# A change to a kernel

A Trainium2 kernel in raw Bass for eight cores. Each change is traced through the code before it is run; then its result is given, and at the end why.

## The inputs

From the reference program:

~~~python
kernel_name = 'mk_seq_postln_d1_jaxref_2048_489fbf'
def setup_inputs(seed: int = 0):
    np.random.seed(seed)
    _w = jnp.asarray
    def _L0_attn_setup():
        import jax, jax.numpy as jnp
        import numpy as np
        B, S, H = (4, 2048, 2048)
        key = jax.random.key(seed)
        k1, k2, k3 = jax.random.split(key, 3)
        xav_qkv = float(np.sqrt(6.0 / (H + 3 * H)))
        xav_out = float(np.sqrt(6.0 / (H + H)))
        return {'hidden_states': jax.random.normal(k1, (B, S, H), dtype=jnp.float32), 'w_qkv': jax.random.uniform(k2, (3 * H, H), minval=-xav_qkv, maxval=xav_qkv, dtype=jnp.float32), 'b_qkv': jnp.zeros((3 * H,), dtype=jnp.float32), 'w_out': jax.random.uniform(k3, (H, H), minval=-xav_out, maxval=xav_out, dtype=jnp.float32), 'b_out': jnp.zeros((H,), dtype=jnp.float32)}
    _L0_attn_in = _L0_attn_setup()
    def _L0_ffn_setup():
        import jax, jax.numpy as jnp
        import numpy as np
        B, S, D, H = (8, 4096, 2048, 5120)
        def ternarize_weight(w):
            abs_mean = jnp.maximum(jnp.mean(jnp.abs(w)), 1e-05)
            thr = 0.7 * abs_mean
            one = jnp.ones((), dtype=w.dtype)
            q = jnp.where(w > thr, one, jnp.where(w < -thr, -one, jnp.zeros((), dtype=w.dtype)))
            return w + jax.lax.stop_gradient(q * abs_mean - w)
        key = jax.random.key(seed)
        k1, k2, k3 = jax.random.split(key, 3)
        x = jax.random.normal(k1, (B, S, D), dtype=jnp.float32)
        w_fc = jax.random.normal(k2, (H, D), dtype=jnp.float32) / np.sqrt(D).astype(np.float32)
        w_proj = jax.random.normal(k3, (D, H), dtype=jnp.float32) / np.sqrt(H).astype(np.float32)
        return {'x': x, 'w_fc': w_fc, 'w_proj': w_proj}
    _L0_ffn_in = _L0_ffn_setup()
    _d = {
        "L0_attn_hidden_states": _L0_attn_in["hidden_states"],
        "L0_attn_w_qkv": _L0_attn_in["w_qkv"],
        "L0_attn_b_qkv": _L0_attn_in["b_qkv"],
        "L0_attn_w_out": _L0_attn_in["w_out"],
        "L0_attn_b_out": _L0_attn_in["b_out"],
        "L0_ffn_w_fc": _L0_ffn_in["w_fc"],
        "L0_ffn_w_proj": _L0_ffn_in["w_proj"],
    }
    _x0 = _d["L0_attn_hidden_states"]
    _d["L0_attn_hidden_states"] = jax.random.normal(jax.random.fold_in(jax.random.key(seed), 1), (8, 2048, 2048), dtype=_x0.dtype)
    del _x0
    return _d
~~~

## The kernel

This version passes the check below. Parts that the changes do not touch are left out, as marked.

~~~python
import contextlib
import numpy as np
import concourse.bass as bass
import concourse.mybir as mybir
from concourse.bass_utils import run_bass_kernel_spmd
# ... lines 6 to 11 stand in the diff
KB = 1024
ENGINES = ("sync", "gpsimd", "scalar", "vector", "tensor")
ENGSEM = {"vector": "sV", "scalar": "sA", "gpsimd": "sG", "tensor": "sP"}
ORDER = (1, 6, 7, 5, 2, 3, 4)
BANK = {1: 0, 2: 0, 6: 1, 5: 1, 3: 1, 7: 2, 4: 2}
# ... lines 17 to 19 left out
TERN_B = {1: 0, 2: 2, 3: 3, 5: 4, 6: 5, 7: 6, 4: 7}
# ... lines 21 to 23 left out
class Prog:
    def __init__(self, nc):
        self.nc = nc
        self.queue = {e: [] for e in ENGINES}
        self.total = {}
    def op(self, eng, fn, waits=(), mark=True):
        tok = None
        waits = list(waits)
        if mark:
            sem = ENGSEM[eng]
            n = self.total.get(sem, 0)
            if eng != "tensor" and n > 1:
                waits.append((sem, n - 1))
            self.total[sem] = n + 1
            tok = (sem, n + 1)
        self.queue[eng].append((fn, [t for t in waits if t is not None],
                                (tok[0], 1) if mark else None))
        return tok
    def dma(self, eng, out, in_, sem, waits=()):
        self.total[sem] = self.total.get(sem, 0) + 16
        self.queue[eng].append((lambda e: e.dma_start(out=out, in_=in_),
                                [t for t in waits if t is not None], (sem, 16)))
        return (sem, self.total[sem])
    def finalize(self):
        nc = self.nc
        handles = {}
        with contextlib.ExitStack() as stack:
            for name in self.total:
                handles[name] = stack.enter_context(nc.semaphore(name))
            with nc.Block() as block:
                def make(eng_name):
                    def run(eng):
                        passed = {}
                        for fn, waits, inc in self.queue[eng_name]:
                            for sem, v in waits:
                                if passed.get(sem, 0) < v:
                                    eng.wait_ge(handles[sem], v)
                                    passed[sem] = v
                            ins = fn(eng)
                            if inc is not None:
                                ins.then_inc(handles[inc[0]], inc[1])
# ... lines 65 to 70 left out
def build_core():
    nc = bass.Bass("TRN2", target_bir_lowering=False)
    def ext(name, shape):
        return nc.dram_tensor(name, shape, F32, kind="ExternalInput").ap()
    xt_in = ext("xt", [2, 8, 128, 2048])
    x_in = ext("x", [2048, 2048])
# ... lines 77 to 81 left out
    bout_in = ext("bout", [128, 2048])
    out_hbm = nc.dram_tensor("out", [2048, 2048], F32, kind="ExternalOutput").ap()
    def scratch(name, shape, dt=BF16):
        return nc.dram_tensor(name, shape, dt).ap()
    xs = scratch("xs", [7, 128, 8192])
    qs = scratch("qs", [2, 7, 128, 8192])
    ks = scratch("ks", [2, 2, 7, 128, 4096])
    vs = scratch("vs", [2, 2, 7, 128, 4096])
    wos = scratch("wos", [2, 7, 128, 8192])
# ... lines 91 to 102 stand in the diff
    def region(name, off, size):
        assert off + size <= AREA, (name, off)
# ... lines 105 to 111 stand in the diff
            if r_off <= off and off + n * size <= r_off + r_size:
                part = ap[:, (off - r_off) // 2:(off - r_off + n * size) // 2]
                return part if dt == BF16 else part.bitcast(dt)
        raise AssertionError((off, n))
# ... lines 116 to 122 left out
    RINV, RS1, NMR1, RS2, NMR2, MV = 0, 16, 32, 48, 64, 80
    CEPS, CABS, CMEAN, CTHR, CNTHR, CS, MCOL = 82, 83, 85, 87, 89, 91, 92
    def col(c, n=1):
        return st[:, c:c + n]
# ... lines 127 to 131 left out
    STG0 = 176 * KB
# ... lines 133 to 143 left out
    pb = [nc.alloc_psum_tensor("pb%d" % i, [128, 512], F32).ap() for i in range(8)]
    P = Prog(nc)
    P.op("gpsimd", lambda e: e.memset(idn, 0.0))
    t_idn = P.op("gpsimd", lambda e: e.affine_select(
        out=idn, in_=idn, compare_op=AL.not_equal, fill=1.0, base=0,
        pattern=[[-1, 128]], channel_multiplier=1), waits=[("sG", P.total["sG"])])
# ... lines 150 to 154 left out
    def stage_take(n=1):
        i = stage_pos[0]
        if n == 2 and i % 2:
            i = (i + 1) % 8
        stage_pos[0] = (i + n) % 8
        free = [t for k in range(i, i + n) for t in stage_free[k]]
        return i, free
    def stage_store(i, n, outs_ins, waits, held=()):
        toks = None
        for out, in_ in outs_ins:
            toks = P.dma("gpsimd", out, in_, "dG%d" % i, waits=waits)
        for k in range(i, i + n):
            stage_free[k] = [toks] + list(held)
        return toks
    def all_stages():
        return [t for free in stage_free for t in free]
    def engines_now():
        return [(x, P.total[x]) for x in ("sV", "sA", "sG")]
    ready = {}
    done = set()
    def stored(key, tok):
        have = ready.setdefault(key, {})
        have[tok[0]] = max(have.get(tok[0], 0), tok[1])
    def when(key):
        assert key in done, key
# ... lines 180 to 192 stand in the diff
            def commit(t):
                stored(key, stage_store(i, 1, store_aps(p, at(raw, 2 * width, BF16)), [t]))
            return vh, vl, free, commit
        return place
    def pieces(src, toks, kind, place, buf, split=False):
        (s11, s12, s21, s22), (t11, t12, t21, t22) = src, toks
        us = 0.69 if buf[0].shape[1] == 512 else 0.43
        def arith(out, a, b, op, waits):
            return P.op("vector", lambda e: e.tensor_tensor(out, a, b, op=op), waits=waits)
# ... lines 202 to 208 stand in the diff
            ap, vh, vl, t, commit = h
            t = P.op("vector", lambda e: e.tensor_tensor(vl, ap, vh, op=AL.subtract), waits=[t])
            commit(t)
            return t
        b1, b3, b2, b4 = buf
# ... lines 214 to 259 left out
        return aps
    def to_a_tokens(dst, kt):
        def aps(p, sl):
# ... lines 263 to 271 stand in the diff
    srcp_pos = [0]
    class Task:
        def __init__(self, keys, src, body, src_wait=None, load_eng="gpsimd"):
# ... lines 275 to 278 left out
        def load(self):
            if self.loaded is None:
                i = srcp_pos[0]
                srcp_pos[0] ^= 1
                waits = list(srcp_free[i])
                if self.src_wait is not None:
                    waits += when(self.src_wait)
                tok = P.dma(self.load_eng, srcp[i], self.src, "d%s%d" % (self.load_eng, i), waits=waits)
# ... lines 287 to 291 left out
    tasks = []
# ... lines 293 to 295 left out
    def task_step():
        t = tasks[0]
        if t.gen is None:
            t.start()
            if len(tasks) > 1 and tasks[1].loaded is None and (
                    tasks[1].src_wait is None or tasks[1].src_wait in done):
                if srcp_free[srcp_pos[0]] is not None:
                    tasks[1].load()
        try:
            return next(t.gen)
        except StopIteration as e:
            srcp_free[t.loaded[0]] = e.value
            tasks.pop(0)
            for k in t.keys:
                done.add(k)
            return 0.0
# ... lines 312 to 319 left out
        while key not in done:
# ... lines 321 to 328 left out
    def prep_task(kind, src, key, store_aps, last, eng="gpsimd"):
# ... lines 330 to 335 left out
    def abs_task(src, c, key):
        def body(i, tok):
            t = P.op("scalar", lambda e: e.activation(
                srcp[i], srcp[i], AF.Abs, accum_out=absacc[:, c:c + 1]), waits=[tok])
# ... lines 340 to 345 left out
    thr_tok = [None, None]
    def tern_stats(w):
# ... lines 348 to 350 left out
        def part2():
            t1 = P.op("tensor", lambda e: e.matmul(
                pb[7][:, 0:1], ones, col(CABS + w), start=True, stop=True),
                waits=[t, t_const] + misc_free[1])
            t2 = P.op("vector", lambda e: e.tensor_scalar(
                col(CMEAN + w), pb[7][:, 0:1], INV_N, EPS, op0=AL.mult, op1=AL.max), waits=[t1])
            misc_free[1] = [t2]
            P.op("vector", lambda e: e.tensor_single_scalar(
                col(CTHR + w), col(CMEAN + w), 0.7, op=AL.mult), waits=[t2])
            t3 = P.op("vector", lambda e: e.tensor_single_scalar(
                col(CNTHR + w), col(CMEAN + w), -0.7, op=AL.mult), waits=[t2])
            thr_tok[w] = t3
            if w == 1:
                t4 = P.op("vector", lambda e: e.tensor_tensor(
                    col(CS), col(CMEAN), col(CMEAN), op=AL.mult), waits=[t2])
                t5 = P.op("vector", lambda e: e.tensor_tensor(
                    col(CS), col(CS), col(CMEAN + 1), op=AL.mult), waits=[t4])
                thr_tok[1] = t5
# ... lines 369 to 387 stand in the diff
                t4 = arith(s2, s1, q11, AL.subtract, [t3])
                t5 = arith(s4, q12, s2, AL.subtract, [t4])
            else:
                t3 = arith(s1, q12, q11, AL.subtract, [t2] + fb)
# ... lines 392 to 400 stand in the diff
        d = fcs[quad][:, :, kg * 512:(kg + 1) * 512]
        return tern_task(0, wfc_in[quad, kg], ("fc", quad), "A",
                         (d[0:4].rearrange("r p c -> p r c"), d[4:8].rearrange("r p c -> p r c")),
                         kg == 3)
    def tern_pr(db, kt):
        d = prs[db][:, :, kt * 512:(kt + 1) * 512]
        return tern_task(1, wpr_in[db, kt], ("pr", db), "B",
                         (d[0:4].rearrange("r p c -> p r c"), d[4:8].rearrange("r p c -> p r c")),
                         kt == 19)
# ... lines 410 to 459 left out
        t2 = P.op("vector", lambda e: e.reciprocal(col(RINV + 8 * qb, 8), pb[6][:, 0:8]), waits=[t])
# ... lines 461 to 481 left out
        toks = []
# ... lines 483 to 494 left out
    bslots16 = {p: B0 + 16 * KB * i for i, p in enumerate(ORDER)}
# ... lines 496 to 498 left out
    bank_ok = {}
# ... lines 500 to 538 left out
        bank_ok[(g, 0)] = [s["c11"]]
    def to_operand(kind, key, place, bias_of=None):
        def run(p, g, tok):
            c = srce[g]
            bias = bias_of(g) if bias_of else None
            cadd(p, g, tok, c, bias)
            if p == 2:
                c11_copy(g, tok, c, bias)
            if p == 4:
                s = state[g]
                toks = [s["c11"], s["c12"], s["c21"], s["c22"]]
                o = (0, 1, 2, 3) if kind == "B" else (0, 2, 1, 3)
                t = run_all(pieces([c[i] for i in o], [toks[i] for i in o], kind,
                                   stage_place(kind, 512, BF16, key, place(g)), sums))
                srce_free[g] = [t, (ENGSEM["scalar"], P.total["sA"])]
        return run
    def to_scores(qb, kt_of, first):
        def run(p, g, tok):
# ... lines 557 to 560 left out
            if p == 4:
# ... lines 562 to 566 left out
                if first and g == 0:
                    m = P.op("vector", lambda e: e.tensor_tensor(
                        rm[qb], a[:, 0:1024], a[:, 1024:2048], op=AL.max), waits=toks + rm_guard)
                else:
                    m = P.op("vector", lambda e: e.tensor_tensor(
                        rm[qb], rm[qb], a[:, 0:1024], op=AL.max), waits=toks + [rm_tok[qb]])
# ... lines 573 to 577 left out
    yt = [[at(SRCP0 + 4 * KB * (2 * g + i), 1024, F32) for i in range(2)] for g in range(2)]
    yt_free = [[[], []], [[], []]]
    bout_t = at(SUM0 + 4 * KB, 1024, F32)
    bout_tok = [None]
    bn_tok = {}
    def stats(rt, chunk, ap, tok):
        bn_tok[rt] = P.op("vector", lambda e: e.bn_stats(
            bn[:, 24 * rt + 6 * chunk:24 * rt + 6 * chunk + 6], ap), waits=[tok])
    def row_scale(rt, rs, nmr):
        t = P.op("vector", lambda e: e.bn_aggr(col(MV, 2), bn[:, 24 * rt:24 * rt + 24]),
                 waits=[bn_tok[rt], mv_free[0]])
        t = P.op("scalar", lambda e: e.activation(
            col(rs + rt), col(MV + 1), AF.Sqrt, bias=col(CEPS)), waits=[t, t_const])
        t = P.op("vector", lambda e: e.reciprocal(col(rs + rt), col(rs + rt)), waits=[t])
        t = P.op("vector", lambda e: e.scalar_tensor_tensor(
            col(nmr + rt), col(MV), -1.0, col(rs + rt), op0=AL.mult, op1=AL.mult), waits=[t])
        mv_free[0] = t
        return t
    mv_free = [None]
# ... lines 597 to 609 stand in the diff
                t = fold(0, 0, pb[3 * g], tok)
                bank_ok[(g, 0)] = [t]
                finish(g, 0, 0, t)
            elif p == 5:
                finish(g, 1, 1, fold(1, 1, c[3], s["c22"]))
            elif p == 3:
                finish(g, 0, 1, fold(0, 1, c[1], s["c12"]))
            elif p == 4:
                t = fold(1, 0, c[2], s["c21"])
                srce_free[g] = [t]
                finish(g, 1, 0, t)
        return run
    def out_step(qb, qh, ob):
        loaded = {}
# ... lines 624 to 638 stand in the diff
            rt = qb * 8 + i * 4 + jt
            stats(rt, 2 * ob + j, yt[g][i][:, 512 * j:512 * (j + 1)], t)
            got[(g, i)] = got.get((g, i), 0) + 1
            if got[(g, i)] == 2:
                r0 = rows_of(qb, i, jt)
                t = P.dma("gpsimd", yraw[r0:r0 + 128, ob * 1024:(ob + 1) * 1024], yt[g][i],
                          "dW%d%d" % (g, i), waits=[t])
                yt_free[g][i] = [t, bn_tok[rt]]
                stored(("y", qb, qh), t)
                if ob == 1:
                    ln1_tok[rt] = row_scale(rt, RS1, NMR1)
# ... lines 650 to 658 stand in the diff
    yin_free = [[], []]
    ycp_free = [[]]
    y1t_queue = []
# ... lines 662 to 664 left out
        for kt in range(8):
            y1t_queue.append(dict(sb=sb, qh=qh, kt=kt, slot=y1t_no[0] % 2))
            y1t_no[0] += 1
    def y1t_load(y):
        sb, qh, kt, i = y["sb"], y["qh"], y["kt"], y["slot"]
        v = yin[i].rearrange("p (r i c) -> p r i c", r=4, i=2)
        for r in range(4):
            r0 = rows_of(sb, r // 2, 2 * qh + r % 2)
            src = yraw[r0:r0 + 128, :].rearrange("p (i c) -> p i c", i=2)[
                :, :, 128 * kt:128 * kt + 128]
            y["tok"] = P.dma("sync", v[:, r], src, "dI%d" % i,
                             waits=(yin_free[i] + when(("y", sb, qh))) if r == 0 else ())
    def y1t_norm(y):
        t = yin[y["slot"]]
        for r in range(4):
            rt = y["sb"] * 8 + (r // 2) * 4 + 2 * y["qh"] + r % 2
            y["ok"] = P.op("scalar", lambda e, r=r, rt=rt: e.activation(
                t[:, 256 * r:256 * (r + 1)], t[:, 256 * r:256 * (r + 1)], AF.Identity,
                bias=col(NMR1 + rt), scale=col(RS1 + rt)), waits=[y["tok"], ln1_tok[rt]])
    def y1t_turn(y):
        sb, qh, kt = y["sb"], y["qh"], y["kt"]
        key = ("y1", sb)
        v = yin[y["slot"]].rearrange("p (r i c) -> p r i c", r=4, i=2)
        pt = None
        for i in range(2):
# ... lines 690 to 693 left out
            cp = P.op("scalar", lambda e, i=i: e.copy(ycp[i], pb[6 + i]),
                      waits=[pt] + ycp_free[0])
# ... lines 696 to 702 left out
        ycp_free[0] = [x, (ENGSEM["scalar"], P.total["sA"])]
        if qh == 1 and kt == 7:
            done.add(key)
    def pump_y1t(n):
        for _ in range(n):
            if y1t_at["norm"]:
                y1t_turn(y1t_at["norm"])
            y1t_at["norm"] = None
            nxt = y1t_queue.pop(0) if y1t_queue else None
            if nxt:
                y1t_load(nxt)
            if y1t_at["load"]:
                y1t_norm(y1t_at["load"])
            y1t_at["norm"], y1t_at["load"] = y1t_at["load"], nxt
    def ensure_any(key):
        while key not in done:
            if y1t_queue or y1t_at["load"] or y1t_at["norm"]:
                pump_y1t(1)
            else:
# ... lines 722 to 728 stand in the diff
            cadd(p, g, tok, c, None)
            def act(i, name):
                s[name] = P.op("vector", lambda e: e.scalar_tensor_tensor(
                    c[i], c[i], 0.0, c[i], op0=AL.max, op1=AL.mult), waits=[s[name]])
            if p == 2:
                c11_copy(g, tok, c, None)
                act(0, "c11")
            elif p == 5:
                act(3, "c22")
            elif p == 3:
                act(1, "c12")
            elif p == 4:
                act(2, "c21")
# ... lines 742 to 830 stand in the diff
    def full_a(slot, g, kt, hl, dt=BF16):
# ... lines 832 to 841 stand in the diff
    for qb in range(2):
        for sb in range(2):
            for qh in range(2):
                last = (sb, qh) == (1, 1)
                def after(qb=qb):
                    done.add(("s", qb))
                    later(1, lambda: max_part1(qb))
                step("full", ("k", sb), lambda p, sb=sb, qh=qh: ks[sb, qh, p - 1], ("q", qb),
                     lambda p, qb=qb: qs[qb, p - 1],
                     to_scores(qb, lambda g, sb=sb, qh=qh: sb * 4 + qh * 2 + g, (sb, qh) == (0, 0)),
                     budget=6.0, after=after if last else None)
    for ob in range(2):
        for sb in range(2):
            for qh in range(2):
                last = (sb, qh) == (1, 1)
                step("full", ("v", sb), lambda p, sb=sb, qh=qh: vs[sb, qh, p - 1], ("wo", ob),
                     lambda p, ob=ob: wos[ob, p - 1],
                     to_operand("B", ("u", ob),
                                lambda g, ob=ob, sb=sb, qh=qh: to_b(us[ob], sb * 4 + qh * 2 + g)),
                     budget=6.0, after=(lambda ob=ob: done.add(("u", ob))) if last else None)
# ... lines 862 to 884 stand in the diff
        return [abs_task(src, c, ("abs", w) if c == 40 * w + 39 else None)
                for src, c in n_abs[40 * w:40 * w + 40]]
    def stats_task(w):
# ... lines 888 to 912 left out
        src = blocks_of(i)
# ... lines 914 to 920 left out
        src = blocks_of(i)
# ... lines 922 to 959 left out
    for kind, x in order[:10]:
        i, tok = raw_next()
# ... lines 962 to 980 left out
    for n in range(2 * len(groups)):
        unit_no[0] = n - 2 * len(groups)
        run_deferred()
        sb, quad, g = groups[n // 2]
# ... lines 985 to 1035 left out
        def add(out, p, b, x, waits):
            if b is None:
                return P.op("vector", lambda e: e.tensor_tensor(out, pb[p - 1], x, op=AL.add),
                            waits=[u[p]] + waits)
            return P.op("vector", lambda e: e.scalar_tensor_tensor(
                out, pb[p - 1], b, x, op0=AL.add, op1=AL.add), waits=[u[p], t_bqkv] + waits)
        t1 = P.op("scalar", lambda e, c=c: e.copy(c[1], pb[0]), waits=[u[1]] + free)
# ... lines 1043 to 1054 left out
        t5 = add(c[1], 5, None, c[2], [t6, t1])
# ... lines 1056 to 1065 left out
        if quad < 4:
            kind, key, aps = "B", ("q", sb), to_b(qs[sb], 2 * kq + g)
        elif quad < 8:
            kind, key, aps = "A", ("k", sb), to_a_tokens(ks[sb], 2 * kq + g)
        else:
            kind, key, aps = "A", ("v", sb), to_a_tokens(vs[sb], 2 * kq + g)
# ... lines 1072 to 1076 left out
            bank_ok[(g, b)] = bank_of_free[3 * g + b + 1]
    misc_free[0] = list(bank_of_free[7])
    srcp_free[:] = raw_free[:2]
    rm_guard[:] = raw_free[2] + [pe_end]
# ... lines 1081 to 1087 stand in the diff
    ring = ring2 = 0
    for u, (i, n) in enumerate(units):
        s = steps[i]
        p = ORDER[n]
        if s["kind"] == "full":
            ring = (ring + ring % 2) % 6
            chunks.append((u, 0, [ring, ring + 1], A0 + 4 * KB * ring, 4096, 0, 3))
            ring = (ring + 2) % 6
        elif s["kind"] == "fc":
# ... lines 1097 to 1106 stand in the diff
    for x in chunks:
        chunk_of.setdefault(x[0], []).append(x)
    next_chunk = [0]
    chunk_tok = {}
    def load_chunks(u):
        while next_chunk[0] < len(chunks):
            cu, c, cells, off, n, part, look = chunks[next_chunk[0]]
            if cu > u + look or any(cell_busy[k] for k in cells):
                return
            i, m = units[cu]
            s = steps[i]
            if s["akey"] not in done:
                if cu > u + 1:
# ... lines 1120 to 1130 stand in the diff
    b_tok = {}
    b_free = {p: [used[(2 * len(groups) - 1, p)]] for p in ORDER}
# ... lines 1133 to 1144 stand in the diff
        p = ORDER[n]
        opens = p in OPENS
        toks = [None, None]
        parts = chunk_of[u]
        for x in parts:
            _, c, cells, off, width, part, _ = x
            for g in range(2):
                bank = 3 * g + BANK[p]
                ops = []
                if s["kind"] == "full":
                    bo = bslots16[p]
                    for kt in range(8):
                        ah, al = full_a(off, g, kt, 0, s["ahi"]), full_a(off, g, kt, 1)
                        bh, bl = full_b(bo, kt, 0, s["bhi"]), full_b(bo, kt, 1)
                        ops += [(ah, bh), (ah, bl), (al, bh)]
# ... lines 1160 to 1174 stand in the diff
                    waits = []
# ... lines 1176 to 1182 stand in the diff
                             waits=waits, mark=end)
                    if end:
                        toks[g] = t
            for k in cells:
# ... lines 1187 to 1195 stand in the diff
        unit_no[0] = u
        run_deferred()
# ... lines 1198 to 1206 stand in the diff
            now = engines_now()
            bout_free[0] = now
            for g in range(2):
# ... lines 1210 to 1253 stand in the diff
_NC_CACHE = []
def kernel(L0_attn_hidden_states, L0_attn_w_qkv, L0_attn_b_qkv, L0_attn_w_out,
           L0_attn_b_out, L0_ffn_w_fc, L0_ffn_w_proj):
# ... lines 1257 to 1286 left out
~~~

## The check

Each version is built for the chip and then run in the instruction-level simulator with its race detector on. The run must end, and the outputs must be finite and agree with the reference within bounds. A version can fail by a data race, a semaphore race, a deadlock, NaN or inf, wrong values, a read of memory that it has not written, or a refusal by the build. The simulator fills memory that was never written with NaN and refuses most reads of bytes that still belong to an earlier tile. The race detector takes semaphore waits and drains, with what follows from them, as order. Queue order serves between TensorE's matmuls and transposes, except in the row-tile case below; on another engine it does not order a compute instruction's write after an earlier compute instruction's read, whatever the distance. It also counts as data races, when nothing orders them, two engines on one PSUM bank and 32-partition quadrant, reads included; two matmuls from different row tiles of one tiling mode into one bank and quadrant; and two Pool instructions in which different Q7 cores both read or both write the same 16 partitions, the cores being counted from each operand's start partition. A wait on an engine's compute instruction covers its earlier compute instructions. Most reads of SBUF or PSUM bytes last written under another tensor's name are refused, padding included.

## Change 1, to the kernel above

~~~diff
--- before.py
+++ after.py
@@ -6,6 +6,7 @@
 F32 = mybir.dt.float32
 BF16 = mybir.dt.bfloat16
 FP16 = mybir.dt.float16
+FP8 = mybir.dt.float8e4
 AL = mybir.AluOpType
 AF = mybir.ActivationFunctionType
 AX = mybir.AxisListType
@@ -91,12 +92,11 @@
     us = scratch("us", [2, 7, 128, 8192])
     es = scratch("es", [2, 2, 7, 128, 4096])
     y1s = scratch("y1s", [2, 7, 128, 8192])
-    fcs = scratch("fcs", [10, 8, 128, 2048])
-    prs = scratch("prs", [2, 8, 128, 10240])
-    hs = scratch("hs", [2, 2, 7, 128, 10240])
+    fcs = scratch("fcs", [10, 8, 128, 2048], FP8)
+    prs = scratch("prs", [2, 8, 128, 10240], FP8)
+    hs = scratch("hs", [2, 4, 7, 128, 5120])
     ss = scratch("ss", [2, 8, 128, 2048], F32)
     yraw = scratch("yraw", [2048, 2048], F32)
-    zraw = scratch("zraw", [2048, 1024], F32)
     AREA = 204 * KB
     base = (nc.sbuf_top - AREA) & ~31
     regions = []
@@ -105,7 +105,7 @@
         ap = nc.alloc_sbuf_tensor_at(name, [128, size // 2], BF16, offset=base + off).ap()
         regions.append((off, size, ap))
     def at(off, n, dt, of=None):
-        size = 4 if dt == F32 else 2
+        size = 4 if dt == F32 else 1 if dt == FP8 else 2
         for r_off, r_size, ap in regions:
             if of is not None and of != r_off:
                 continue
@@ -180,13 +180,13 @@
         return list(ready[key].items())
     sums = [at(SUM0 + 2 * KB * i, 512, F32) for i in range(4)]
     sum_half = [at(SUM0 + KB * i, 256, F32) for i in range(4)]
-    def stage_place(kind, width, hi_dt, key, store_aps):
+    def stage_place(kind, width, hi_dt, key, store_aps, parts=2):
         def place(p):
             i, free = stage_take()
             raw = STG0 + 2 * KB * i
             if kind == "A":
-                vh = at(raw, 1024, hi_dt).rearrange("p (a h c) -> p a h c", a=2, h=2)[:, :, 0, :]
-                vl = at(raw, 1024, BF16).rearrange("p (a h c) -> p a h c", a=2, h=2)[:, :, 1, :]
+                vh = at(raw, 1024, hi_dt).rearrange("p (a h c) -> p a h c", a=parts, h=2)[:, :, 0, :]
+                vl = at(raw, 1024, BF16).rearrange("p (a h c) -> p a h c", a=parts, h=2)[:, :, 1, :]
             else:
                 vh = at(raw, 2 * width, hi_dt)[:, 0:width]
                 vl = at(raw, 2 * width, BF16)[:, width:2 * width]
@@ -202,7 +202,7 @@
         def high(p, ap, waits):
             vh, vl, free, commit = place(p)
             if kind == "A" and len(vh.shape) == 3:
-                ap = ap.rearrange("p (a c) -> p a c", a=2)
+                ap = ap.rearrange("p (a c) -> p a c", a=vh.shape[1])
             t = P.op("scalar", lambda e: e.activation(vh, ap, AF.Copy), waits=waits + free)
             return ap, vh, vl, t, commit
         def low(h):
@@ -263,9 +263,10 @@
             return [(dst[:, p - 1, :, kt * 512:(kt + 1) * 512].rearrange("q p c -> p q c"),
                      sl.rearrange("p (q c) -> p q c", q=2))]
         return aps
-    def to_a_weights(dst, kg):
+    def to_a_rows(dst, kt):
         def aps(p, sl):
-            return [(dst[p - 1, :, kg * 1024:(kg + 1) * 1024], sl)]
+            return [(dst[:, p - 1, :, kt * 256:(kt + 1) * 256].rearrange("j p c -> p j c"),
+                     sl.rearrange("p (j c) -> p j c", j=4))]
         return aps
     srcp = [at(SRCP0 + 8 * KB * i, 2048, F32) for i in range(2)] + [at(RM0 + 4 * KB, 2048, F32)]
     srcp_free = [[], []]
@@ -369,19 +370,18 @@
         later(2, part2)
     def tern_task(w, src, key, kind, dst_q, last):
         def body(i, tok):
-            a, fa = stage_take(2)
-            q = at(STG0 + 2 * KB * a, 2048, BF16)
+            a, fa = stage_take()
+            q = at(STG0 + 2 * KB * a, 2048, FP8)
             t1 = P.op("vector", lambda e: e.tensor_scalar(
-                q, srcp[i], col(CNTHR + w), None, op0=AL.is_lt), waits=[tok, thr_tok[w]] + fa)
+                q, srcp[i], col(CNTHR + w), None, op0=AL.is_lt, saturate=False), waits=[tok, thr_tok[w]] + fa)
             t2 = P.op("vector", lambda e: e.scalar_tensor_tensor(
-                q, srcp[i], col(CTHR + w), q, op0=AL.is_gt, op1=AL.subtract), waits=[t1])
-            yield 3.6
-            b, fb = stage_take(2)
-            s = at(STG0 + 2 * KB * b, 2048, BF16)
+                q, srcp[i], col(CTHR + w), q, op0=AL.is_gt, op1=AL.subtract, saturate=False), waits=[t1])
+            b, fb = stage_take()
+            s = at(STG0 + 2 * KB * b, 2048, FP8)
             q11, q12, q21, q22 = [q[:, 512 * k:512 * (k + 1)] for k in range(4)]
             s1, s2, s3, s4 = [s[:, 512 * k:512 * (k + 1)] for k in range(4)]
             def arith(out, x, y, op, waits):
-                return P.op("vector", lambda e: e.tensor_tensor(out, x, y, op=op), waits=waits)
+                return P.op("vector", lambda e: e.tensor_tensor(out, x, y, op=op, saturate=False), waits=waits)
             if kind == "A":
                 t3 = arith(s1, q21, q22, AL.add, [t2] + fb)
                 arith(s3, q11, q21, AL.subtract, [])
@@ -392,9 +392,9 @@
                 arith(s3, q22, q12, AL.subtract, [])
                 t4 = arith(s2, q22, s1, AL.subtract, [t3])
                 t5 = arith(s4, q21, s2, AL.subtract, [t4])
-            stored(key, stage_store(a, 2, [(dst_q[0], q.rearrange("p (r c) -> p r c", r=4))], [t2], [t5]))
-            stored(key, stage_store(b, 2, [(dst_q[1], s.rearrange("p (r c) -> p r c", r=4))], [t5]))
-            yield 1.8
+            stored(key, stage_store(a, 1, [(dst_q[0], q.rearrange("p (r c) -> p r c", r=4))], [t2], [t5]))
+            stored(key, stage_store(b, 1, [(dst_q[1], s.rearrange("p (r c) -> p r c", r=4))], [t5]))
+            yield 6.0
             return [t2]
         return Task([key] if last else [], src, body)
     def tern_fc(quad, kg):
@@ -597,13 +597,13 @@
     ln1_tok = {}
     def rows_of(sb, i, jt):
         return sb * 1024 + i * 512 + jt * 128
-    def to_rows(tiles, scale_of, c_waits, finish):
+    def to_rows(tile_of, scale_of, c_waits, finish):
         def run(p, g, tok):
             c = srce[g]
             s = state[g]
             cadd(p, g, tok, c, None)
             def fold(i, j, ap, t):
-                y = (tiles or zt)[g][i][:, 512 * j:512 * (j + 1)]
+                y = tile_of(g, i, j)
                 return P.op("vector", lambda e: e.scalar_tensor_tensor(
                     y, ap, scale_of(g, i), y, op0=AL.mult, op1=AL.add), waits=[t] + c_waits(g, i))
             if p == 2:
@@ -624,15 +624,20 @@
         got = {}
         def begin():
             if qh == 0 and qb == 0:
-                bout_tok[0] = P.dma("sync", bout_t, bout_in[:, ob * 1024:(ob + 1) * 1024], "dC",
+                bout_tok[0] = P.dma("gpsimd", bout_t, bout_in[:, ob * 1024:(ob + 1) * 1024], "dD",
                                     waits=bout_free[0])
             for g in range(2):
                 for i in range(2):
                     r0 = rows_of(qb, i, 2 * qh + g)
-                    t = P.dma("gpsimd", yt[g][i], x_in[r0:r0 + 128, ob * 1024:(ob + 1) * 1024],
-                              "dY%d%d" % (g, i), waits=yt_free[g][i])
-                    loaded[(g, i)] = P.op("gpsimd", lambda e, g=g, i=i: e.tensor_tensor(
-                        yt[g][i], yt[g][i], bout_t, op=AL.add), waits=[t, bout_tok[0]])
+                    loaded[(g, i)] = P.dma("gpsimd", yt[g][i],
+                                           x_in[r0:r0 + 128, ob * 1024:(ob + 1) * 1024],
+                                           "dY%d%d" % (g, i), waits=yt_free[g][i])
+        def begin2():
+            for g in range(2):
+                for i in range(2):
+                    loaded[(g, i)] = P.op("vector", lambda e, g=g, i=i: e.tensor_tensor(
+                        yt[g][i], yt[g][i], bout_t, op=AL.add),
+                        waits=[loaded[(g, i)], bout_tok[0]])
             bout_free[0] = [loaded[(1, 1)]]
         def finish(g, i, j, t):
             jt = 2 * qh + g
@@ -650,9 +655,9 @@
                     if (g, i) == (1, 1):
                         done.add(("y", qb, qh))
                         later(2, lambda: add_y1t(qb, qh))
-        run = to_rows(yt, lambda g, i: col(RINV + qb * 8 + i * 4 + 2 * qh + g),
+        run = to_rows(lambda g, i, j: yt[g][i][:, 512 * j:512 * (j + 1)], lambda g, i: col(RINV + qb * 8 + i * 4 + 2 * qh + g),
                       lambda g, i: [loaded[(g, i)], rinv_tok[qb]], finish)
-        return begin, run
+        return begin, begin2, run
     bout_free = [[]]
     yin = [at(RM0 + 4 * KB * i, 1024, F32) for i in range(2)]
     ycp = [at(RM0 + 8 * KB + 2 * KB * i, 512, F32) for i in range(2)]
@@ -722,7 +727,6 @@
                 assert tasks, key
                 task_step()
     def to_hidden(sb, quad):
-        base_run = None
         def run(p, g, tok):
             c = srce[g]
             s = state[g]
@@ -742,89 +746,60 @@
                 t = run_all(pieces([c[0], c[2], c[1], c[3]],
                                    [s["c11"], s["c21"], s["c12"], s["c22"]], "A", stage_place(
                                        "A", 512, BF16, ("h", sb),
-                                       to_a_tokens(hs[sb], 2 * quad + g)), sums))
+                                       to_a_rows(hs[sb], 2 * quad + g), 4), sums))
                 srce_free[g] = [t, (ENGSEM["scalar"], P.total["sA"])]
         return run
     SRCE2 = 162 * KB
-    zt_off = (178 * KB, 182 * KB, 186 * KB, 190 * KB)
-    zt_free = [[[], []], [[], []]]
-    a2_off = (152 * KB, 194 * KB, 142 * KB)
-    ln2_tok = {}
-    def ffn2_step(sb, qh, db, last):
+    zt_off = [178 * KB + 2 * KB * k for k in range(7)] + [140 * KB]
+    zt_free = [[[] for _ in range(4)] for _ in range(2)]
+    a2_off = (192 * KB, 152 * KB, 142 * KB)
+    def ffn2_step(sb, jt):
         loaded = {}
-        got = {}
+        got = [0, 0]
         def begin():
-            for g in range(2):
-                for i in range(2):
-                    jt = 2 * qh + g
-                    r0 = rows_of(sb, i, jt)
-                    rt = sb * 8 + i * 4 + jt
-                    t = P.dma("gpsimd", zt[g][i], yraw[r0:r0 + 128, db * 1024:(db + 1) * 1024],
-                              "dY%d%d" % (g, i), waits=zt_free[g][i])
-                    loaded[(g, i)] = P.op("scalar", lambda e, g=g, i=i, rt=rt: e.activation(
-                        zt[g][i], zt[g][i], AF.Identity, bias=col(NMR1 + rt), scale=col(RS1 + rt)),
-                        waits=[t, ln1_tok[rt]])
+            for i in range(2):
+                r0 = rows_of(sb, i, jt)
+                for k in range(4):
+                    loaded[(i, k)] = P.dma("gpsimd", zt[i][k], yraw[r0:r0 + 128, 512 * k:512 * (k + 1)],
+                                           "dZ%d%d" % (i, k), waits=zt_free[i][k])
+        def begin2():
+            for i in range(2):
+                rt = sb * 8 + i * 4 + jt
+                for k in range(4):
+                    loaded[(i, k)] = P.op("scalar", lambda e, i=i, k=k, rt=rt: e.activation(
+                        zt[i][k], zt[i][k], AF.Identity, bias=col(NMR1 + rt), scale=col(RS1 + rt)),
+                        waits=[loaded[(i, k)], ln1_tok[rt]])
         def finish(g, i, j, t):
-            jt = 2 * qh + g
             rt = sb * 8 + i * 4 + jt
-            stats(rt, 2 * db + j, zt[g][i][:, 512 * j:512 * (j + 1)], t)
-            got[(g, i)] = got.get((g, i), 0) + 1
-            if got[(g, i)] < 2:
+            stats(rt, 2 * g + j, zt[i][2 * g + j], t)
+            got[i] += 1
+            if got[i] < 4:
                 return
             r0 = rows_of(sb, i, jt)
-            if db == 0:
-                t = P.dma("gpsimd", zraw[r0:r0 + 128, :], zt[g][i], "dW%d%d" % (g, i), waits=[t])
-                zt_free[g][i] = [t, bn_tok[rt]]
-                stored(("z", rt), t)
-                done.add(("z", rt))
-                return
             n = row_scale(rt, RS2, NMR2)
-            def apply(ap, waits):
-                return P.op("scalar", lambda e: e.activation(
-                    ap, ap, AF.Identity, bias=col(NMR2 + rt), scale=col(RS2 + rt)), waits=waits)
-            a = apply(zt[g][i], [n])
-            t = P.dma("gpsimd", out_hbm[r0:r0 + 128, 1024:2048], zt[g][i], "dW%d%d" % (g, i),
-                      waits=[a])
-            if last:
-                z, zl = early[(g, i)]
-            else:
-                z = zt[g][i]
-                zl = P.dma("gpsimd", z, zraw[r0:r0 + 128, :], "dY%d%d" % (g, i),
-                           waits=[t] + when(("z", rt)))
-            a = apply(z, [zl, n])
-            t = P.dma("gpsimd", out_hbm[r0:r0 + 128, 0:1024], z, "dO%d%d" % (g, i), waits=[a])
-            zt_free[g][i] = [t]
-        early = {}
-        def load_early(tok):
-            for g in range(2):
-                for i in range(2):
-                    jt = 2 * qh + g
-                    rt = sb * 8 + i * 4 + jt
-                    r0 = rows_of(sb, i, jt)
-                    z = early_z[2 * g + i]
-                    zl = P.dma("sync", z, zraw[r0:r0 + 128, :], "dZ%d%d" % (g, i),
-                               waits=[tok] + when(("z", rt)))
-                    early[(g, i)] = (z, zl)
-        rows = to_rows(None, lambda g, i: col(CS), lambda g, i: [loaded[(g, i)], thr_tok[1]], finish)
-        def run(p, g, tok):
-            rows(p, g, tok)
-            if last and p == 1 and g == 1:
-                load_early(tok)
-        return begin, run
+            for k in range(4):
+                a = P.op("scalar", lambda e, i=i, k=k, rt=rt: e.activation(
+                    zt[i][k], zt[i][k], AF.Identity, bias=col(NMR2 + rt), scale=col(RS2 + rt)),
+                    waits=[n])
+                t = P.dma("gpsimd", out_hbm[r0:r0 + 128, 512 * k:512 * (k + 1)], zt[i][k],
+                          "dO%d%d" % (i, k), waits=[a])
+                zt_free[i][k] = [t]
+        run = to_rows(lambda g, i, j: zt[i][2 * g + j], lambda g, i: col(CS),
+                      lambda g, i: [loaded[(i, 2 * g)], loaded[(i, 2 * g + 1)], thr_tok[1]], finish)
+        return begin, begin2, run
     main_regions = list(regions)
     regions.clear()
-    for k in range(7):
-        region("bw%d" % k, 20 * KB * k, 20 * KB)
+    for k in range(14):
+        region("bw%d" % k, 10 * KB * k, 10 * KB)
     for k in range(3):
         region("aw%d" % k, a2_off[k], 10 * KB)
     for g in range(2):
         region("cw%d" % g, SRCE2 + 8 * KB * g, 8 * KB)
-        for i in range(2):
-            region("z%d%d" % (g, i), zt_off[2 * g + i], 4 * KB)
+    for k in range(8):
+        region("z%d" % k, zt_off[k], 2 * KB)
     srce2 = [[at(SRCE2 + 8 * KB * g + 2 * KB * k, 512, F32) for k in range(4)] for g in range(2)]
-    zt = [[at(zt_off[2 * g + i], 1024, F32) for i in range(2)] for g in range(2)]
-    early_z = [at(4 * KB * k, 1024, F32) for k in range(4)]
-    b2 = {p: at(20 * KB * i, 10240, BF16) for i, p in enumerate(ORDER)}
+    zt = [[at(zt_off[4 * i + k], 512, F32) for k in range(4)] for i in range(2)]
+    b2 = {(p, d): at(10 * KB * (2 * i + d), 10240, FP8) for i, p in enumerate(ORDER) for d in range(2)}
     a2 = [at(a2_off[k], 5120, BF16) for k in range(3)]
     regions[:] = main_regions
     steps = []
@@ -832,10 +807,10 @@
         return at(slot, 4096, dt)[:, kt * 512 + hl * 256 + g * 128:kt * 512 + hl * 256 + g * 128 + 128]
     def full_b(slot, kt, hl, dt=BF16):
         return at(slot, 8192, dt)[:, kt * 1024 + hl * 512:kt * 1024 + hl * 512 + 512]
-    def step(kind, akey, asrc, bkey, bsrc, run, begin=None, budget=0.0, y1t=0, ahi=BF16, bhi=BF16,
-             after=None):
+    def step(kind, akey, asrc, bkey, bsrc, run, begin=None, begin2=None, budget=0.0, y1t=0,
+             ahi=BF16, bhi=BF16, after=None):
         steps.append(dict(kind=kind, akey=akey, asrc=asrc, bkey=bkey, bsrc=bsrc, run=run,
-                          begin=begin, budget=budget, y1t=y1t, ahi=ahi, bhi=bhi, after=after))
+                          begin=begin, begin2=begin2, budget=budget, y1t=y1t, ahi=ahi, bhi=bhi, after=after))
     def bias_cols(quad):
         return lambda g: (bqkv[:, 4 * quad + g:4 * quad + g + 1],
                           bqkv[:, 4 * quad + 2 + g:4 * quad + 2 + g + 1])
@@ -862,23 +837,21 @@
     for ob in range(2):
         for qb in range(2):
             for qh in range(2):
-                begin, run = out_step(qb, qh, ob)
+                begin, begin2, run = out_step(qb, qh, ob)
                 step("full", ("e", qb), lambda p, qb=qb, qh=qh: es[qb, qh, p - 1], ("u", ob),
-                     lambda p, ob=ob: us[ob, p - 1], run, begin=begin, budget=0.0,
-                     y1t=1 if ob else 0, ahi=FP16)
+                     lambda p, ob=ob: us[ob, p - 1], run, begin=begin, begin2=begin2,
+                     budget=0.0, y1t=1 if ob else 0, ahi=FP16)
     for sb in range(2):
         for quad in range(10):
             step("fc", ("fc", quad), lambda p, quad=quad: fcs[quad, TERN_A[p]], ("y1", sb),
-                 lambda p, sb=sb: y1s[sb, p - 1], to_hidden(sb, quad), y1t=(quad % 2 + 1) if sb == 0 else 0,
+                 lambda p, sb=sb: y1s[sb, p - 1], to_hidden(sb, quad), budget=2.0, y1t=0.5 if sb == 0 else 0,
                  bhi=FP16,
                  after=(lambda sb=sb: done.add(("h", sb))) if quad == 9 else None)
-    for db in range(2):
-        for sb in range(2):
-            for qh in range(2):
-                last = (db, sb, qh) == (1, 1, 1)
-                begin, run = ffn2_step(sb, qh, db, last)
-                step("pr", ("h", sb), lambda p, sb=sb, qh=qh: hs[sb, qh, p - 1], ("pr", db),
-                     lambda p, db=db: prs[db, TERN_B[p]], run, begin=begin)
+    for sb in range(2):
+        for jt in range(4):
+            begin, begin2, run = ffn2_step(sb, jt)
+            step("pr", ("h", sb), lambda p, sb=sb, jt=jt: hs[sb, jt, p - 1], ("pr", 1),
+                 lambda p: None, run, begin=begin, begin2=begin2)
     n_abs = [(wfc_in[q, k], 4 * q + k) for q in range(10) for k in range(4)] + \
         [(wpr_in[d, k], 40 + 20 * d + k) for d in range(2) for k in range(20)]
     def abs_group(w):
@@ -1081,7 +1054,6 @@
     racc_free[0] = raw_free[2] + [pe_end]
     tasks.extend(t for t, _ in background)
     tasks.extend([tern_fc(q, k) for q in range(10) for k in range(4)])
-    tasks.extend([tern_pr(d, k) for d in range(2) for k in range(20)])
     units = [(i, n) for i in range(len(steps)) for n in range(7)]
     cell_free = [[pe_end] for _ in range(6)]
     chunks = []
@@ -1097,10 +1069,9 @@
             chunks.append((u, 0, [ring], A0 + 4 * KB * ring, 2048, 0, 6))
             ring = (ring + 1) % 6
         else:
-            for c in range(2):
-                k = 6 + ring2 % 3
-                ring2 += 1
-                chunks.append((u, c, [k], k - 6, 5120, c, 2))
+            k = 6 + ring2 % 3
+            ring2 += 1
+            chunks.append((u, 0, [k], k - 6, 5120, 0, 2))
     cell_free += [[] for _ in range(3)]
     cell_busy = [False] * 8 + [True]
     chunk_of = {}
@@ -1120,11 +1091,10 @@
                     return
                 ensure_any(s["akey"])
             src = s["asrc"](ORDER[m])
-            if s["kind"] == "pr":
-                src = src[:, 5120 * part:5120 * (part + 1)]
             waits = [t for k in cells for t in cell_free[k]] + when(s["akey"])
-            chunk_tok[(cu, c)] = P.dma("sync", a2[off] if s["kind"] == "pr" else at(off, n, BF16), src, "dA%d" % cells[0],
-                                       waits=waits)
+            chunk_tok[(cu, c)] = P.dma(
+                "sync", a2[off] if s["kind"] == "pr" else at(off, n, FP8 if s["kind"] == "fc" else BF16),
+                src, "dA%d" % cells[0], waits=waits)
             for k in cells:
                 cell_busy[k] = True
             next_chunk[0] += 1
@@ -1133,12 +1103,12 @@
     def load_b(i, p):
         s = steps[i]
         ensure_any(s["bkey"])
-        if s["kind"] == "pr":
-            dst = b2[p]
-        else:
-            dst = at(bslots16[p], 8192, BF16)
-        b_tok[p] = P.dma("sync", dst, s["bsrc"](p), "dB%d" % p,
+        b_tok[p] = P.dma("sync", at(bslots16[p], 8192, BF16), s["bsrc"](p), "dB%d" % p,
                          waits=b_free.get(p, []) + when(s["bkey"]))
+    def load_b2(k, waits):
+        p, d = ORDER[k // 2], k % 2
+        b_tok[(p, d)] = P.dma("sync", b2[(p, d)], prs[d, TERN_B[p]], "dP%d" % k,
+                              waits=waits + when(("pr", d)))
     def product(u):
         i, n = units[u]
         s = steps[i]
@@ -1160,15 +1130,14 @@
                 elif s["kind"] == "fc":
                     bo = bslots16[p]
                     for kt in range(8):
-                        a = at(off, 2048, BF16)[:, kt * 256 + g * 128:kt * 256 + g * 128 + 128]
+                        a = at(off, 2048, FP8)[:, kt * 256 + g * 128:kt * 256 + g * 128 + 128]
                         ops += [(a, full_b(bo, kt, 0, s["bhi"])), (a, full_b(bo, kt, 1))]
                 else:
-                    for kt in range(10):
-                        b = b2[p][:, (10 * part + kt) * 512:(10 * part + kt + 1) * 512]
-                        a = a2[off]
+                    for kt in range(20):
+                        b = b2[(p, g)][:, kt * 512:(kt + 1) * 512]
                         for hl in range(2):
-                            o = kt * 512 + hl * 256 + g * 128
-                            ops.append((a[:, o:o + 128], b))
+                            o = kt * 256 + hl * 128
+                            ops.append((a2[off][:, o:o + 128], b))
                 for k, (lhs, rhs) in enumerate(ops):
                     first = k == 0 and c == 0
                     end = k == len(ops) - 1
@@ -1176,7 +1145,8 @@
                     if k == 0:
                         waits = [chunk_tok[(u, c)]]
                         if c == 0:
-                            waits += [b_tok[p]] + bank_ok.get((g, BANK[p]), [])
+                            waits += [b_tok[(p, g) if s["kind"] == "pr" else p]]
+                            waits += bank_ok.get((g, BANK[p]), [])
                     t = P.op("tensor", lambda e, lhs=lhs, rhs=rhs, bank=bank,
                              go=(first and opens), end=(end and x is parts[-1]): e.matmul(
                                  pb[bank], lhs, rhs, start=go, stop=end, skip_group_check=True),
@@ -1187,9 +1157,11 @@
                 cell_free[k] = [toks[1]]
                 cell_busy[k] = False
         return p, toks
-    for p in ORDER:
+    y1t_due = [0.0]
+    load_b(0, ORDER[0])
+    load_chunks(0)
+    for p in ORDER[1:]:
         load_b(0, p)
-    load_chunks(0)
     for u in range(len(units)):
         i, n = units[u]
         s = steps[i]
@@ -1198,9 +1170,15 @@
         if s["kind"] == "pr" and n == 0 and steps[i - 1]["kind"] == "fc":
             for g in range(2):
                 srce[g] = srce2[g]
+        if n == 0 and s["kind"] == "fc" and steps[i - 1]["kind"] == "full":
+            for g in range(2):
+                srcp_free[g] = yt_free[g][0] + yt_free[g][1]
+            tasks.extend([tern_pr(d, k) for d in range(2) for k in range(20)])
         if n == 0 and s["kind"] == "fc" and steps[i + 1]["kind"] == "pr":
-            cell_free[6] = [t for a in yt_free for b in a for t in b]
-            cell_free[7] = yin_free[0] + yin_free[1] + ycp_free[0]
+            while tasks:
+                task_step()
+            cell_free[6] = yin_free[0] + yin_free[1] + ycp_free[0]
+            cell_free[7] = srcp_free[0] + srcp_free[1]
         load_chunks(u)
         if n == 0 and s["akey"][0] == "e" and steps[i - 1]["akey"][0] == "v":
             assert not tasks
@@ -1210,44 +1188,47 @@
                 yt_free[g] = [now, now]
             yin_free[:] = [now, now]
             ycp_free[0] = now
-        if n == 0 and s["begin"]:
-            s["begin"]()
         p, toks = product(u)
         b_free[p] = [toks[1]]
         nxt = steps[i + 1] if i + 1 < len(steps) else None
         if nxt is not None and nxt["bkey"] != s["bkey"]:
-            if nxt["kind"] == s["kind"] or (nxt["kind"] == "fc" and s["kind"] == "full"):
+            if nxt["kind"] != "pr":
                 load_b(i + 1, p)
-            elif n >= 1 and n < 6:
-                q = ORDER[n - 1]
-                b_free[q] = list(b_free[ORDER[n - 1]]) + [toks[1]]
-                if n - 1 < 4:
-                    load_b(i + 1, q)
+            elif n < 6:
+                for k in range(14):
+                    if (10 * k + 9) // 16 == n:
+                        load_b2(k, [toks[1]])
         if p == 4:
             finish_begun()
         for g in range(2):
             s["run"](p, g, toks[g])
         if n == 6 and s["after"]:
             s["after"]()
+        if n == 0 and s["begin"]:
+            s["begin"]()
+        if n == 2 and s["begin2"]:
+            s["begin2"]()
         if nxt is not None and nxt["kind"] == "pr" and s["kind"] == "fc" and n == 6:
-            tail = [toks[1]] + engines_now() + all_stages()
-            for q in ORDER[4:]:
-                b_free[q] = tail
-                load_b(i + 1, q)
+            tail = [toks[1]] + engines_now() + all_stages() + cell_free[7]
+            for k in range(14):
+                if (10 * k + 9) // 16 >= 6:
+                    load_b2(k, tail if k == 13 else [toks[1]])
             cell_free[8] = tail
             cell_busy[8] = False
+            for k in range(4):
+                zt_free[0][k] = tail
+                zt_free[1][k] = tail
             for g in range(2):
-                zt_free[g] = [tail, tail]
                 srce_free[g] = tail
         if s["kind"] != "pr":
             pump(s["budget"])
-            pump_y1t(s["y1t"])
-            if s["kind"] == "full" and s["akey"][0] == "e":
-                pass
+            y1t_due[0] += s["y1t"]
+            if y1t_due[0] >= 1:
+                y1t_due[0] -= 1
+                pump_y1t(1)
         if u + 1 < len(units):
             load_chunks(u + 1)
-    finals = [("dW%d%d" % (g, i), P.total["dW%d%d" % (g, i)]) for g in range(2) for i in range(2)]
-    finals += [("dO%d%d" % (g, i), P.total["dO%d%d" % (g, i)]) for g in range(2) for i in range(2)]
+    finals = [("dO%d%d" % (i, k), P.total["dO%d%d" % (i, k)]) for i in range(2) for k in range(4)]
     P.op("sync", lambda e: e.nop(), waits=finals, mark=False)
     P.finalize()
     return nc
~~~

### Trace

1. The diff, in order.
- `FP8` is added; `fcs` and `prs` become FP8; `hs` becomes [2,4,7,128,5120]; `zraw` goes.
- `at` takes a 1-byte size; `stage_place` gets `parts`; `high` uses `vh.shape[1]`.
- `to_a_weights` becomes `to_a_rows`.
- `tern_task` uses one 2 KiB stage per half, FP8, `saturate=False`, one yield.
- `to_rows` takes `tile_of`. `out_step` gains `begin2`, the bias add moves from Pool to Vector, and `bout` loads on gpsimd with `dD`.
- `ffn2_step(sb, jt)` covers all 2048 columns: `dZik`, `dOik`, eight 2 KiB `zt` tiles.
- Second-FFN regions: 14 `bw` of 10 KiB, new `a2_off`.
- Steps and chunks: `begin2`, one `pr` chunk per unit, `pr` tasks queued later.
- Loads: `load_b2` with `dP%d`; `begin` runs after the product; `y1t_due`; `finals` is `dO` only.

2. Values in FP8. q is in {-1,0,1}; s1 in ±2; s2 = s1 - q in ±3; s4 in ±4. Small integers are exact in a 3-bit mantissa. The in-place second op has equal FP8 input and output steps. No value overflows, so turning saturation off changes nothing numerically.

3. Stage bytes. `at(STG0 + 2 * KB * a, 2048, FP8)`: 2048 bytes, 1024 BF16 elements bitcast, exactly one stage. Are a and b distinct? `stage_take` advances by 1, and nothing else takes a stage between them because the mid yield is gone. Writing q waits `fa`, writing s1 waits `fb`; s3 follows s1 on the same queue behind that wait. Stage a is released with `[toks] + [t5]`, so the later vector reads of q are covered.

4. `hs` layout. Stage A with parts=4: 1024 BF16 as (4, 2, 128): per token block j, 128 high then 128 low. `to_a_rows` writes 256 columns per j at kt*256, kt = 2*quad+g in 0..19, ending at 5120. The product reads `o = kt * 256 + hl * 128`, 128 wide: kt=0 reads 0..128 and 128..256; kt=19, hl=1 reads 4992..5120. `ap.rearrange(..., a=4)` on 512 columns gives [128,4,128], matching `vh`. Consistent.

5. Output mapping. g now selects `b2[(p, g)]`, the column half; i the Strassen row half; j the 512-column half. `zt[i][2g+j]` is stored at column 512*(2g+j), and stats chunk 2g+j follows the same rule. `got[i]` reaches 4: with order 1,6,7,5,2,3,4, i=0 gets (0,0) at p=2 and (0,1) at p=3 for both g, so 4 at p=3, g=1; i=1 gets (1,1) at p=5 and (1,0) at p=4, so 4 at p=4, g=1. `row_scale` then waits `bn_tok[rt]`, the last stats, covering the earlier ones.

6. Is `loaded` set before use? `begin` runs at n=0, `begin2` at n=2 after `run`. The first fold is p=5, n=3. The waits `loaded[(i, 2g)]` and `loaded[(i, 2g+1)]` are then scalar tokens of the Identity ops, which wait the `dZ` loads. In `out_step`, likewise, they are vector tokens, and `bout_free` takes the last one, covering all four adds.

7. Second-FFN space in KiB: `bw` 0-140, `z7` 140-142, a2[2] 142-152, a2[1] 152-162, `cw` 162-178, `z0..6` 178-192, a2[0] 192-202. No overlap, under 204.

8. `load_b2` against live B slots. Reuse follows 16 KiB slots from offset 0 (the offset definition is left out; the removed 20 KiB rule, loading for n at most 4, agrees with 0). k=0 ends in slot 0, loaded after n=0; k=1 (10-20) at n=1; k=8 (80-90): 89//16=5; k=9: 99//16=6, at the tail. Each waits `toks[1]`, the g=1 end of the current unit. TensorE matmuls complete in program order, as the Trainium skill's TensorE page states, so all earlier reads of those slots are over. k=9..12 end at 130. If A cells take 112-136, the last `fc` chunks are read before `toks[1]` and no further chunk lands there; k=13 waits the full `tail`. The definition of `A0` is left out, so this much is inferred.

9. Are keys done? `while tasks: task_step()` at n=0 of the last `fc` step finishes all 40 `pr` tasks before the first `load_b2`, which comes after that unit's product. `when(("pr", d))` asserts and supplies all store tokens. `b_tok[(p, g)]` exists for all 14 before `pr` starts, and each g's first matmul waits its own.

10. `srcp` reuse. `srcp_free[g] = yt_free[g][0] + yt_free[g][1]`: srcp[g] is SRCP0+8g KiB, exactly yt[g][0..1]. The final `e` step has already set these to its `dW` stores and `bn_tok`. `tasks` is empty at `e` start by the assert, so no preload is outstanding. Closed.

11. A cells 6-8. At n=0 of the last `fc` step cell 6 (192 KiB) takes `yin_free` and `ycp_free`, and cell 7 (152 KiB) takes `srcp_free`, after the tasks drained. The first `pr` chunk can load only from two units ahead, later than that. Cell 8 stays busy until `tail`. Old cell 6 stood at 152 with `yt_free`, so the swap agrees with the new offsets. Each reuse waits `cell_free[k] = [toks[1]]`, so one `dA` DMA per cell is in flight.

12. `tail` covers engines, all stage stores, PE and `cell_free[7]`; `zt_free` and `srce_free` both take it, and it is formed after `run` for n=6. The `yraw` reads carry no direct wait, but `y1t_load` waited `when(("y", sb, qh))`, and the y1 transposes, y1s stores and FFN matmuls follow from it. Closed by that chain.

13. Does `zt` reuse hold? `zt_free[i][k] = [t]` is the `dO` store; the next `begin` runs one unit later and waits it. The store waits the scalar op, which waits n, which follows all folds and stats. Final waits cover eight `dO` semaphores, issued in both halves.

14. Deadlock: every wait names an already emitted token, so queues cannot form a cycle. `y1t_due` of 0.5 merely slows pumping; `ensure_any(("y1", 1))` completes the rest before loading.

15. Legality. FP8 with FP16 or BF16 operands in one matmul: the Trainium skill does not say they must match. `saturate` is a builder keyword that the printed lines neither confirm nor deny. Semaphores added stay below the 256 on the core, of which some are reserved. Whether `dP%d` or `dD` is used in a left-out line cannot be seen.

16. Weighing. No fault was found in the printed lines. The riskiest access is `load_b2` writing 10 KiB slots over live 16 KiB slots; `(10 * k + 9) // 16 == n` with `[toks[1]]` closes it, and `tail` closes k=13. Remaining risk lies in builder acceptance of the FP8 operands. The forecast is a pass.

Verdict before the run: it passes the check (chance of passing: 77 in 100).

### Result

The version passed the check. It also gave the right result on a Trainium2 chip.

## Why change 1 passed

A near version failed with a data race:

~~~text
RaceCondition: Single-core race (core 0)
WRITE(stg_56) without proper synchronization with prior op READ(stg_56) that updates dG5 to 1920, but this WRITE only waited on dG5 >= 1904. The prior op is SDMA packets on SWDGE queue 0 (qPoolDynamic) engines 0,1,2,3,4,5,6,7,8,9,10,11,12,13,14,15 (#1106 on engine 0).
Prior Instruction I-3991 :  PL DMACopy out=[dt.float8e4@prs_set+512:[[10240, 128], [1310720, 4], [1, 512]]] in=[dt.float8e4@stg_56_set+10240:[[16384, 128], [512, 4], [1, 512]]] queue=qPoolDynamic mode=Copy oob_is_err=True cce_op=AluOpType.bypass single_packet=False ant_dge_precooked=False  update:S[dG5]+=16
[cut]
~~~

From that version to this one:

~~~diff
--- before.py
+++ after.py
@@ -377,5 +377,4 @@
             t2 = P.op("vector", lambda e: e.scalar_tensor_tensor(
                 q, srcp[i], col(CTHR + w), q, op0=AL.is_gt, op1=AL.subtract, saturate=False), waits=[t1])
-            yield 3.6
             b, fb = stage_take()
             s = at(STG0 + 2 * KB * b, 2048, FP8)
@@ -396,5 +395,5 @@
             stored(key, stage_store(a, 1, [(dst_q[0], q.rearrange("p (r c) -> p r c", r=4))], [t2], [t5]))
             stored(key, stage_store(b, 1, [(dst_q[1], s.rearrange("p (r c) -> p r c", r=4))], [t5]))
-            yield 1.8
+            yield 6.0
             return [t2]
         return Task([key] if last else [], src, body)
~~~

The place most easily broken is the span from a stage's take to its store. `stage_take` hands out `stage_free[k]` without marking the stage held; only `stage_store` replaces that list. In `tern_task`, `a, fa = stage_take()` and `b, fb = stage_take()` now run back to back, and both `stored(...)` calls come before `yield 6.0`. So no other user can take a stage before the new tokens are recorded, and a and b differ.

The near version had `yield 3.6` after q was written to a. Its message names the q store: destination offset 512 over four rows is `dst_q[0]` for db 0, kt 1, and source byte 10240 is stage 5. That store raises dG5 to 1920, while the write waited only for 1904, the value held before it. The write is unnamed. Likely it is s itself: seven takes during the yield bring the eight-slot ring back to 5, so b equals a and fb is stale. An interloper that had already committed on stage 5 would have used 1920 first.

The rule comes from the code and the message: a slot's free token must be current when it is taken again. The unchanged kernel also yielded there, but it queued all its `tern_task` work before the units and asserts `not tasks` at the first `e` unit, so no such yield could span a `y1t_turn`, which runs only later. That turn is likely the source of the seven takes, but its stage calls, `pump` and `finish_begun` are left out.

The trace in hindsight. Step 3 decided it: "nothing else takes a stage between them because the mid yield is gone", together with its release tokens, is the point the near version's race turns on. Step 16 names `load_b2` as the riskiest access instead; the runs shown put the danger at the stage ring. Step 8 rested on the left-out `A0` and `B0`, as it says, and step 15 left open unseen semaphore names. The result settles step 15's doubts about `saturate=False` and FP8 beside BF16 or FP16 in a matmul: the build accepts both, and the chip run gave the right result.

To carry over. When a generator takes slots from a ring whose free tokens are updated only at the store, check that no yield stands between take and store, or count the takes other code can make meanwhile against the ring's length.
